# A change to a kernel

A Trainium2 kernel in Tile for eight cores. Each change is traced through the code before it is run; then its result is given, and at the end why.

## The inputs

From the reference program:

~~~python
kernel_name = 'mk_macaron_d1_jaxref_r8_fdc081'
_drawn_inputs = setup_float32
def setup_float32(seed: int=0):
    np.random.seed(seed)
    _w = jnp.asarray
    def _L0_attn_setup():
        import jax, jax.numpy as jnp
        import numpy as np
        EMBED_DIM = 128
        NUM_HEADS = 16
        HEAD_DIM = EMBED_DIM // NUM_HEADS
        MASKED = True
        key = jax.random.key(0)
        ks = jax.random.split(key, 9)
        B, S, E = (4, 256, EMBED_DIM)
        sc = 1.0 / np.sqrt(E)
        return {'x': jax.random.normal(ks[0], (B, S, E), jnp.float32), 'wq': jax.random.normal(ks[1], (E, E), jnp.float32) * sc, 'bq': jax.random.normal(ks[2], (E,), jnp.float32) * 0.02, 'wk': jax.random.normal(ks[3], (E, E), jnp.float32) * sc, 'bk': jax.random.normal(ks[4], (E,), jnp.float32) * 0.02, 'wv': jax.random.normal(ks[5], (E, E), jnp.float32) * sc, 'bv': jax.random.normal(ks[6], (E,), jnp.float32) * 0.02, 'wo': jax.random.normal(ks[7], (E, E), jnp.float32) * sc, 'bo': jax.random.normal(ks[8], (E,), jnp.float32) * 0.02}
    _L0_attn_in = _L0_attn_setup()
    def _L0_ffn_setup():
        import jax, jax.numpy as jnp
        import numpy as np
        N_EXP = 8
        TOP_K = 2
        CAPACITY_FACTOR = 1.25
        key = jax.random.key(0)
        ks = jax.random.split(key, 5)
        B, T, D = (4, 128, 128)
        H = 4 * D
        E = N_EXP
        x = jax.random.normal(ks[0], (B, T, D), jnp.float32)
        gate_w = jax.random.normal(ks[1], (D, E), jnp.float32) * 0.02
        c_fc = jax.random.normal(ks[2], (E, D, H), jnp.float32) * 0.02
        fc_bias = jnp.zeros((E, 1, H), jnp.float32)
        c_proj = jax.random.normal(ks[3], (E, H, D), jnp.float32) * 0.02
        proj_bias = jnp.zeros((E, 1, D), jnp.float32)
        return dict(x=x, gate_w=gate_w, c_fc=c_fc, fc_bias=fc_bias, c_proj=c_proj, proj_bias=proj_bias)
    _L0_ffn_in = _L0_ffn_setup()
    _d = {'L0_attn_x': _L0_attn_in['x'], 'L0_attn_wq': _L0_attn_in['wq'], 'L0_attn_bq': _L0_attn_in['bq'], 'L0_attn_wk': _L0_attn_in['wk'], 'L0_attn_bk': _L0_attn_in['bk'], 'L0_attn_wv': _L0_attn_in['wv'], 'L0_attn_bv': _L0_attn_in['bv'], 'L0_attn_wo': _L0_attn_in['wo'], 'L0_attn_bo': _L0_attn_in['bo'], 'L0_ffn_gate_w': _L0_ffn_in['gate_w'], 'L0_ffn_c_fc': _L0_ffn_in['c_fc'], 'L0_ffn_fc_bias': _L0_ffn_in['fc_bias'], 'L0_ffn_c_proj': _L0_ffn_in['c_proj'], 'L0_ffn_proj_bias': _L0_ffn_in['proj_bias']}
    _x0 = _d['L0_attn_x']
    _d['L0_attn_x'] = jax.random.normal(jax.random.fold_in(jax.random.key(0), 1), (4, 1024, 128), dtype=_x0.dtype)
    del _x0
    return _d
def setup_float32(seed=0):
    import zlib
    import numpy as np
    out = dict(_drawn_inputs(seed))
    spreads = {'L0_ffn_fc_bias': (0.0, 0.452), 'L0_ffn_proj_bias': (0.0, 0.1)}
    factors = {'L0_attn_bq': 8.0, 'L0_attn_bk': 8.0, 'L0_attn_bo': 2.694}
    for name, (base, spread) in spreads.items():
        noise = np.random.default_rng([zlib.crc32(name.encode()), seed]).standard_normal(out[name].shape)
        drawn = base * np.exp(spread * noise) if base else spread * noise
        out[name] = jnp.asarray(drawn.astype(out[name].dtype))
    for name, factor in factors.items():
        out[name] = (out[name] * factor).astype(out[name].dtype)
    return out
def setup_inputs():
    return {k: jnp.asarray(v).astype(jnp.bfloat16) for k, v in setup_float32(0).items()}
~~~

## The kernel

This version passes the check below. Lines that stand in the diff are not repeated here, as marked.

~~~python
import numpy as np
import ml_dtypes
import concourse.bass as bass
import concourse.tile as tile
from concourse import mybir
from concourse.kernels.custom_comms.operand import DstId, remote_transfer
from concourse.kernels.custom_comms.subchip_allgather import plan
from concourse.libnrt import PhysicalAddress, get_dma_mask_from_physical
BF = mybir.dt.bfloat16
F32 = mybir.dt.float32
AF = mybir.ActivationFunctionType
ALU = mybir.AluOpType
AX = mybir.AxisListType
CHIP = [list(range(8))]
CAP = 1280.0
EPS = 1e-5
SCALE = float(1.0 / np.sqrt(8.0))
def input_shard_spec():
    return {"L0_attn_x": (("core_a", "core_b"), None, None)}
def _consts():
    bf = ml_dtypes.bfloat16
    i = np.arange(128)
    c = np.arange(64)
    per = np.zeros((8, 128, 64 + 128 + 8), np.float32)
    big = float(ml_dtypes.finfo(bf).max)
    for r in range(8):
        p, b = r % 2, r // 2
        m = np.zeros((128, 64), np.float32)
        m[:64] = c[:64, None] <= c[None, :]
        m[64:] = c[:64, None] <= c[None, :] - 1 + p
        per[r, :, 0:64] = m * big
        per[r, :, 64:192] = i[:, None] < i[None, :] + p
        per[r, :, 192:200] = (np.arange(8) // 2 < b)[None, :]
    sh = np.zeros((128, 128 * 3 + 16), np.float32)
    sh[:, 0:128] = np.eye(128)
    sh[:, 128:256] = np.eye(128)
    sh[127, 128:256] -= 1.0
    sh[:, 256:384] = i[:, None] < i[None, :]
    sh[:, 384:400] = i[:, None] // 8 == np.arange(16)[None, :]
    return per.astype(bf), sh.astype(bf)
def kernel(tc, ins, outs):
    from contextlib import ExitStack
    with ExitStack() as st:
        _kernel(tc, ins, outs[0], st)
def _kernel(tc, ins, out, st):
    nc = tc.nc
    v, s, t, g = nc.vector, nc.scalar, nc.tensor, nc.gpsimd
    P = 128
    HALF = ((0, 1), (2, 3))
    per_np, sh_np = _consts()
# ... lines 51 to 357 stand in the diff
                    es = wk.tile([P, 1024], BF, name="es", tag="es", bufs=4)
# ... lines 359 to 369 stand in the diff
                        t.matmul(
# ... lines 371 to 424 stand in the diff
~~~

## The check

Each version is built for the chip and then run in the instruction-level simulator with its race detector on. The run must end, and the outputs must be finite and agree with the reference within bounds. A version can fail by a data race, a semaphore race, a deadlock, NaN or inf, wrong values, a read of memory that it has not written, or a refusal by the build. The simulator fills memory that was never written with NaN and refuses most reads of bytes that still belong to an earlier tile. Tile gives a tile its slot at its first write; tiles of one tag take their slots in the order in which the code first writes them, while other ready work may be reordered; a deadlock over slots is found when the kernel is built. The race detector takes semaphore waits and drains, with what follows from them, as order. Queue order serves between TensorE's matmuls and transposes, except in the row-tile case below; on another engine it does not order a compute instruction's write after an earlier compute instruction's read, whatever the distance. It also counts as data races, when nothing orders them, two engines on one PSUM bank and 32-partition quadrant, reads included; two matmuls from different row tiles of one tiling mode into one bank and quadrant; and two Pool instructions in which different Q7 cores both read or both write the same 16 partitions, the cores being counted from each operand's start partition. A wait on an engine's compute instruction covers its earlier compute instructions. Most reads of SBUF or PSUM bytes last written under another tensor's name are refused, padding included.

## Change 1, to the kernel above

~~~diff
--- before.py
+++ after.py
@@ -51,307 +51,380 @@
     per_d = nc.inline_tensor(per_np, name="percore")
     sh_d = nc.inline_tensor(sh_np, name="shconst")
     pid = nc.sync.partition_id()
+    vpid, tpid = v.partition_id(), t.partition_id()
     cp = st.enter_context(tc.sbuf_pool(name="cp", bufs=1))
-    Gs = [[cp.tile([P, 8, 32], BF, name=f"G{k}{h}") for h in (0, 1)] for k in (0, 1)]
+    GA = cp.tile([P, 8, 64], BF, name="GA")
+    GB = [cp.tile([P, 8, 32], BF, name=f"GB{h}") for h in (0, 1)]
     ko = [cp.tile([P, 2, 256], BF, name=f"ko{h}") for h in (0, 1)]
-    every = [cp.tile([P, 8, 256], BF, name=f"every{h}") for h in (0, 1)]
+    every = [cp.tile([P, 2, 8, 128], BF, name=f"every{h}") for h in (0, 1)]
     cc = st.enter_context(
-        tc.collective(
-            replica_groups=CHIP, shared_outs=[x[:] for x in (*Gs[0], *Gs[1], *ko, *every)], sems=7))
+        tc.collective(replica_groups=CHIP, shared_outs=[x[:] for x in (GA, *GB, *ko, *every)], sems=7))
     wk = st.enter_context(tc.sbuf_pool(name="wk", bufs=2))
     ps = st.enter_context(tc.psum_pool(name="ps", bufs=3))
+    st.enter_context(tc.manual_schedule())
     def big(nm):
         return ps.tile([P, 2, 512], F32, name=nm, tag="big", bufs=3)
     def small(nm, shape=(P, 512), dt=F32, tag="small"):
         return ps.tile(list(shape), dt, name=nm, tag=tag, bufs=1)
-    xt = cp.tile([P, 4, 128], BF, name="xt")
-    xv = ins["L0_attn_x"][0].rearrange("(j i q) d -> i j q d", j=4, i=128, q=2)
-    nc.sync.dma_start(out=xt[:], in_=xv[:, :, bass.ds(pid % 2, 1), :].rearrange("i j q d -> i j (q d)"))
+    xf = cp.tile([P, 4, 2, 128], BF, name="xf")
+    nc.sync.dma_start(out=xf[:], in_=ins["L0_attn_x"][0].rearrange("(j i q) d -> i j q d", j=4, i=128, q=2))
     sh = cp.tile([P, 400], BF, name="sh")
-    s.dma_start(out=sh[:], in_=sh_d[:, :])
     W1r = [cp.tile([P, 2, 512], BF, name=f"w1r{k}") for k in range(4)]
     W1 = cp.tile([P, 8, 512], BF, name="w1")
     W2 = [cp.tile([P, 2, 4, 128], BF, name=f"w2_{k}") for k in range(4)]
     gw = cp.tile([P, 8], BF, name="gw")
-    s.dma_start(out=W1r[0][:], in_=ins["L0_ffn_c_fc"][0:2].rearrange("e d h -> d e h"))
+    per = cp.tile([P, 200], BF, name="per")
+    b2 = cp.tile([P, 128], BF, name="b2")
+    bcol = cp.tile([P, 3], BF, name="bcol")
+    bo2 = cp.tile([P, 128], BF, name="bo2")
+    borow = cp.tile([1, 128], BF, name="borow")
+    wraw = cp.tile([P, 4, 128], BF, name="wraw")
+    def load_w1(q, k):
+        q.dma_start(out=W1r[k][:], in_=ins["L0_ffn_c_fc"][2 * k : 2 * k + 2].rearrange("e d h -> d e h"))
+    s.dma_start(out=sh[:], in_=sh_d[:, :])
+    load_w1(nc.sync, 0)
     s.dma_start(out=gw[:], in_=ins["L0_ffn_gate_w"][:, :])
+    load_w1(nc.sync, 1)
     s.dma_start(out=W1[127:128, :, :], in_=ins["L0_ffn_fc_bias"][:, :, :].rearrange("e o h -> o e h"))
-    per = cp.tile([P, 200], BF, name="per")
-    for k in (1, 2, 3):
-        (nc.sync, s)[k % 2].dma_start(out=W1r[k][:], in_=ins["L0_ffn_c_fc"][2 * k : 2 * k + 2].rearrange("e d h -> d e h"))
+    load_w1(s, 2)
+    load_w1(nc.sync, 3)
     nc.sync.dma_start(out=per[:], in_=per_d[bass.ds(pid, 1), :, :].rearrange("o p f -> (o p) f"))
     for k in range(4):
         nc.sync.dma_start(
             out=W2[k][:], in_=ins["L0_ffn_c_proj"][2 * k : 2 * k + 2].rearrange("e (p c) d -> p e c d", c=4))
     ident, drop, tri, hmask = sh[:, 0:128], sh[:, 128:256], sh[:, 256:384], sh[:, 384:400]
     cmask, ptri, earl = per[:, 0:64], per[:, 64:192], per[:, 192:200]
-    b2 = cp.tile([P, 128], BF, name="b2")
-    g.memset(b2[:], 0.0)
-    bcol = cp.tile([P, 3], BF, name="bcol")
-    bo2 = cp.tile([P, 128], BF, name="bo2")
-    borow = cp.tile([1, 128], BF, name="borow")
-    wraw = cp.tile([P, 4, 128], BF, name="wraw")
-    mhalf = cp.tile([P, 4], F32, name="mhalf")
-    g.memset(mhalf[:], -0.5)
+    warm = cp.tile([P, 2], F32, name="warm")
+    g.memset(warm[:], 0.0)
     iota8 = cp.tile([P, 8], F32, name="iota8")
     g.iota(iota8[:], pattern=[[1, 8]], base=0, channel_multiplier=0, allow_small_or_imprecise_dtypes=True)
-    warm = cp.tile([P, 1], F32, name="warm")
-    s.activation(out=warm[:], in_=mhalf[:, 0:1], func=AF.Gelu)
-    ones = cp.tile([P, 128], BF, name="ones")
-    g.memset(ones[:], 1.0)
-    zeros = cp.tile([P, 288], BF, name="zeros")
+    s.activation(out=warm[:, 1:2], in_=warm[:, 0:1], func=AF.Gelu)
     gwf = cp.tile([P, 8], BF, name="gwf")
-    g.memset(gwf[:], 0.0)
+    v.memset(gwf[:], 0.0)
     fxT = [cp.tile([P, 256], BF, name=f"fxT{h}") for h in (0, 1)]
     for h in (0, 1):
-        g.memset(fxT[h][:], 1.0)
-    def layernorm(src, dst, js, tag):
-        n = len(js)
-        stt = wk.tile([P, n, 6], F32, name="bst", tag="bst" + tag)
-        mv = wk.tile([P, n, 2], F32, name="mv", tag="mv" + tag)
-        for k, j in enumerate(js):
-            v.bn_stats(out=stt[:, k, :], in_=src[:, j, :])
-            v.bn_aggr(out=mv[:, k, :], in_=stt[:, k, :])
-        ve = wk.tile([P, n], F32, name="ve", tag="ve" + tag)
-        v.tensor_scalar(out=ve[:], in0=mv[:, :, 1], scalar1=EPS, scalar2=None, op0=ALU.add)
-        rs = wk.tile([P, n], F32, name="rs", tag="rs" + tag)
-        g.tensor_tensor(out=rs[:], in0=ve[:], in1=mhalf[:, 0:n], op=ALU.pow)
-        for k, j in enumerate(js):
-            v.tensor_scalar(
-                out=dst[:, j, :], in0=src[:, j, :], scalar1=mv[:, k, 0:1], scalar2=rs[:, k : k + 1],
-                op0=ALU.subtract, op1=ALU.mult,
-            )
-    def transposed(src, js, dst, rows=128):
+        v.memset(fxT[h][:], 1.0)
+    ones = cp.tile([P, 128], BF, name="ones")
+    v.memset(ones[:], 1.0)
+    zeros = cp.tile([P, 288], BF, name="zeros")
+    v.memset(zeros[:], 0.0)
+    wb = cp.tile([P, 4, 128], BF, name="wb")
+    g.memset(wb[:], 0.0)
+    g.memset(b2[:], 0.0)
+    g.memset(bo2[:], 0.0)
+    vA = [cp.tile([P, 4, 16, 9], BF, name=f"vA{h}") for h in (0, 1)]
+    esp = [cp.tile([P, 4, 256], BF, name=f"esp{k}") for k in range(4)]
+    esq = cp.tile([P, 16, 128], BF, name="esq")
+    for h in (0, 1):
+        v.memset(vA[h][:, :, :, 8:9], 1.0)
+    for x in esp:
+        v.memset(x[:, :, 0:64], 0.0)
+    v.memset(esq[:, :, 0:64], 0.0)
+    class Norm:
+        def __init__(self, src, dst, js, tag):
+            self.src, self.dst, self.js, self.tag = src, dst, js, tag
+        def stats(self):
+            n = len(self.js)
+            stt = wk.tile([P, n, 6], F32, name="bst", tag="bst" + self.tag)
+            self.mv = wk.tile([P, n, 2], F32, name="mv", tag="mv" + self.tag)
+            self.rs = wk.tile([P, n], F32, name="rs", tag="rs" + self.tag)
+            for k, j in enumerate(self.js):
+                v.bn_stats(out=stt[:, k, :], in_=self.src(j))
+            for k, j in enumerate(self.js):
+                v.bn_aggr(out=self.mv[:, k, :], in_=stt[:, k, :])
+            g.tensor_scalar(out=self.rs[:], in0=self.mv[:, :, 1], scalar1=EPS, scalar2=-0.5, op0=ALU.add, op1=ALU.pow)
+        def apply(self):
+            for k, j in enumerate(self.js):
+                v.tensor_scalar(
+                    out=self.dst[:, j, :], in0=self.src(j), scalar1=self.mv[:, k, 0:1], scalar2=self.rs[:, k : k + 1],
+                    op0=ALU.subtract, op1=ALU.mult,
+                )
+    def transpose2(src, js):
         pt = small("pt", (P, 256), BF)
         for k, j in enumerate(js):
             t.transpose(pt[:, 128 * k : 128 * (k + 1)], src[:, j, :], ident)
-        v.tensor_copy(out=dst, in_=pt[0:rows, 0 : 128 * len(js)])
+        return pt
+    HALF = ((0, 1), (2, 3))
     class Ffn:
-        def __init__(self, nm, k):
-            self.nm = nm
-            self.G, self.sems = Gs[k], (cc.sems[2 * k], cc.sems[2 * k + 1])
+        def __init__(self, nm, src, pieces):
+            self.nm, self.src, self.pieces = nm, src, pieces
             self.xn = cp.tile([P, 4, 128], BF, name=nm + "xn", tag="ffnxn")
-            self.xT = fxT
-            self.oh = [cp.tile([P, 2, 16], BF, name=f"{nm}oh{h}") for h in (0, 1)]
+            self.ln = [Norm(src, self.xn, HALF[h], "f") for h in (0, 1)]
+            self.oh = [cp.tile([P, len(js), 16], BF, name=f"{nm}oh{k}") for k, (_, _, js) in enumerate(pieces)]
+            self.base = [cp.tile([P, 24], BF, name=f"{nm}base{k}") for k in range(len(pieces))]
             self.ohw = cp.tile([P, 4, 16], F32, name=nm + "ohw", tag="ffnohw")
             self.W = cp.tile([P, 4, 8], F32, name=nm + "W", tag="ffnW")
-            self.base = [cp.tile([P, 24], BF, name=f"{nm}base{h}") for h in (0, 1)]
-            self.wb = cp.tile([P, 4, 128], BF, name=nm + "wb", tag="ffnwb")
             self.WT = cp.tile([P, 512], BF, name=nm + "WT", tag="ffnWT")
-        def norm(self, src, h):
-            layernorm(src, self.xn, HALF[h], "f")
-            transposed(self.xn, HALF[h], self.xT[h][0:127, :], 127)
-        def route(self, h):
-            lg = small("lg", (P, 2, 8))
-            for k in (0, 1):
-                t.matmul(lg[:, k, :], lhsT=self.xT[h][:, 128 * k : 128 * k + 128], rhs=gwf[:], start=True, stop=True)
-            ls = wk.tile([P, 2, 8], F32, name="ls", tag="ls")
-            v.tensor_copy(out=ls[:], in_=lg[:])
-            mx = wk.tile([P, 2, 8], F32, name="mx", tag="mx")
-            ix = wk.tile([P, 2, 8], mybir.dt.uint32, name="ix", tag="ix")
-            for k in (0, 1):
-                v.max(out=mx[:, k, :], in_=ls[:, k, :])
-                v.max_index(out=ix[:, k, :], in_max=mx[:, k, :], in_values=ls[:, k, :])
-            ixf = wk.tile([P, 4], F32, name="ixf", tag="ixf")
-            v.tensor_copy(out=ixf[:].rearrange("p (a b) -> p a b", a=2), in_=ix[:, :, 0:2])
-            ohv = self.oh[h][:].rearrange("p j (k e) -> p (j k) e", k=2)
+            self.hT = [[None] * 8, [None] * 8]
+            self.lg = {}
+            self.op = {}
+        def tr(self, h):
+            self.pt = transpose2(self.xn, HALF[h])
+        def evac(self, h):
+            v.tensor_copy(out=fxT[h][0:127, :], in_=self.pt[0:127, :])
+        def gate(self, k, js):
+            n = len(self.pieces[k][2])
+            if k not in self.lg:
+                self.lg[k] = small("lg", (P, n, 8))
+            for j in js:
+                t.matmul(
+                    self.lg[k][:, j - self.pieces[k][2][0], :], lhsT=fxT[j // 2][:, 128 * (j % 2) : 128 * (j % 2) + 128],
+                    rhs=gwf[:], start=True, stop=True)
+        def route(self, k):
+            G, sem, js = self.pieces[k]
+            n = len(js)
+            ls = wk.tile([P, n, 8], F32, name="ls", tag=f"ls{n}")
+            v.tensor_copy(out=ls[:], in_=self.lg[k][:])
+            mx = wk.tile([P, n, 8], F32, name="mx", tag=f"mx{n}")
+            ix = wk.tile([P, n, 8], mybir.dt.uint32, name="ix", tag=f"ix{n}")
+            for a in range(n):
+                v.max(out=mx[:, a, :], in_=ls[:, a, :])
+            for a in range(n):
+                v.max_index(out=ix[:, a, :], in_max=mx[:, a, :], in_values=ls[:, a, :])
+            ixf = wk.tile([P, 2 * n], F32, name="ixf", tag=f"ixf{n}")
+            v.tensor_copy(out=ixf[:].rearrange("p (a b) -> p a b", b=2), in_=ix[:, :, 0:2])
+            ohv = self.oh[k][:].rearrange("p j (k e) -> p (j k) e", k=2)
             v.tensor_tensor(
-                out=ohv, in0=iota8[:, None, :].to_broadcast([P, 4, 8]),
-                in1=ixf[:, :, None].to_broadcast([P, 4, 8]), op=ALU.is_equal,
+                out=ohv, in0=iota8[:, None, :].to_broadcast([P, 2 * n, 8]),
+                in1=ixf[:, :, None].to_broadcast([P, 2 * n, 8]), op=ALU.is_equal,
             )
-            d = wk.tile([P, 2], F32, name="d", tag="d")
+            self.inc = cc.remote_dma_broadcast_einops(
+                G[:], self.oh[k][:].rearrange("p j f -> p (j f)"), remote_sem=sem, repeat="R p f -> S p R f")
+            d = wk.tile([P, n], F32, name="d", tag=f"d{n}")
             v.tensor_tensor(out=d[:], in0=mx[:, :, 0], in1=mx[:, :, 1], op=ALU.subtract)
-            th = wk.tile([P, 2], F32, name="th", tag="th")
-            s.activation(out=th[:], in_=d[:], func=AF.Tanh, scale=0.5)
-            pw = wk.tile([P, 2, 2], F32, name="pw", tag="pw")
+            self.d = d
+        def probs(self, k):
+            n = len(self.pieces[k][2])
+            j0 = self.pieces[k][2][0]
+            th = wk.tile([P, n], F32, name="th", tag=f"th{n}")
+            s.activation(out=th[:], in_=self.d[:], func=AF.Tanh, scale=0.5)
+            pw = wk.tile([P, n, 2], F32, name="pw", tag=f"pw{n}")
             g.tensor_scalar(out=pw[:, :, 0], in0=th[:], scalar1=0.25, scalar2=0.25, op0=ALU.mult, op1=ALU.add)
             g.tensor_scalar(out=pw[:, :, 1], in0=th[:], scalar1=-0.25, scalar2=0.25, op0=ALU.mult, op1=ALU.add)
             g.tensor_tensor(
-                out=self.ohw[:, 2 * h : 2 * h + 2, :].rearrange("p j (k e) -> p (j k) e", k=2), in0=ohv,
-                in1=pw[:].rearrange("p j k -> p (j k)")[:, :, None].to_broadcast([P, 4, 8]), op=ALU.mult)
-        def send(self, h):
-            self.inc = cc.remote_dma_broadcast_einops(
-                self.G[h][:], self.oh[h][:].rearrange("p j f -> p (j f)"), remote_sem=self.sems[h], repeat="R p f -> S p R f")
-            cc.wait_inc(self.sems[h], self.inc, acquire=[self.G[h][:]])
-        def counts(self, h):
-            gm = wk.tile([P, 8, 32], BF, name="gm", tag="gm")
-            G = self.G[h]
-            v.tensor_tensor(out=gm[:], in0=G[:], in1=earl[:, :, None].to_broadcast([P, 8, 32]), op=ALU.mult)
-            with nc.allow_low_precision("counts up to 16 are exact in bf16"):
-                v.tensor_reduce(out=self.base[h][:, 0:16], in_=gm[:].rearrange("p r (j f) -> p f r j", j=2), axis=AX.XY, op=ALU.add)
+                out=self.ohw[:, j0 : j0 + n, :].rearrange("p j (k e) -> p (j k) e", k=2),
+                in0=self.oh[k][:].rearrange("p j (k e) -> p (j k) e", k=2),
+                in1=pw[:].rearrange("p j k -> p (j k)")[:, :, None].to_broadcast([P, 2 * n, 8]), op=ALU.mult)
+        def counts(self, k):
+            G, sem, js = self.pieces[k]
+            n = len(js)
+            cc.wait_inc(sem, self.inc, acquire=[G[:]])
+            gm = wk.tile([P, 8, 16 * n], BF, name="gm", tag=f"gm{n}")
+            v.tensor_tensor(out=gm[:], in0=G[:], in1=earl[:, :, None].to_broadcast([P, 8, 16 * n]), op=ALU.mult)
+            with nc.allow_low_precision("counts up to 32 are exact in bf16"):
                 v.tensor_reduce(
-                    out=self.base[h][:, 16:24], in_=G[:].rearrange("p r (j f) -> p f r j", j=2)[:, 0:8], axis=AX.XY, op=ALU.add)
+                    out=self.base[k][:, 16:24], in_=G[:].rearrange("p r (j f) -> p f r j", j=n)[:, 0:8], axis=AX.XY, op=ALU.add)
+                v.tensor_reduce(out=self.base[k][:, 0:16], in_=gm[:].rearrange("p r (j f) -> p f r j", j=n), axis=AX.XY, op=ALU.add)
         def ranks(self):
             rk = small("rk", (P, 4, 16))
             first = True
-            for h in (0, 1):
-                t.matmul(rk[:, :, :], lhsT=ones[:], rhs=self.base[h][:, None, 0:16].to_broadcast([P, 4, 16]), start=first, stop=False)
-                first = False
-                t.matmul(rk[:, :, 8:16], lhsT=ones[:], rhs=self.base[h][:, None, 16:24].to_broadcast([P, 4, 8]), start=False, stop=False)
-                own = self.oh[h]
-                peer = self.G[h][:].rearrange("p (b q) f -> p b q f", q=2)[:, bass.ds(tpid // 2, 1), bass.ds(1 - tpid % 2, 1), :]
-                peer = peer.rearrange("p b q (j f) -> p (b q j) f", j=2)
-                for src, tr in ((own[:], tri), (peer, ptri)):
-                    t.matmul(rk[:, 2 * h : 2 * h + 2, :], lhsT=tr, rhs=src, start=False, stop=False)
-                    for k in (0, 1):
-                        j = 2 * h + k
+            for k, (G, sem, js) in enumerate(self.pieces):
+                n, j0 = len(js), js[0]
+                peer = G[:].rearrange("p (b q) f -> p b q f", q=2)[:, bass.ds(tpid // 2, 1), bass.ds(1 - tpid % 2, 1), :]
+                peer = peer.rearrange("p b q (j f) -> p (b q j) f", j=n)
+                for src, tr in ((self.oh[k][:], tri), (peer, ptri)):
+                    if first:
+                        t.matmul(rk[:, :, :], lhsT=ones[:], rhs=zeros[:, 0:64].rearrange("p (j f) -> p j f", j=4), start=True, stop=False)
+                        first = False
+                    t.matmul(rk[:, j0 : j0 + n, :], lhsT=tr, rhs=src, start=False, stop=False)
+                    for a, j in enumerate(js):
                         if j < 3:
                             t.matmul(
-                                rk[:, j + 1 : 4, :], lhsT=ones[:], rhs=src[:, k : k + 1, :].to_broadcast([P, 3 - j, 16]),
+                                rk[:, j + 1 : 4, :], lhsT=ones[:], rhs=src[:, a : a + 1, :].to_broadcast([P, 3 - j, 16]),
                                 start=False, stop=False)
-            t.matmul(rk[:, :, :], lhsT=ones[:], rhs=zeros[:, 0:64].rearrange("p (j f) -> p j f", j=4), start=False, stop=True)
+            for k in range(len(self.pieces)):
+                t.matmul(rk[:, :, 8:16], lhsT=ones[:], rhs=self.base[k][:, None, 16:24].to_broadcast([P, 4, 8]), start=False, stop=False)
+                t.matmul(
+                    rk[:, :, :], lhsT=ones[:], rhs=self.base[k][:, None, 0:16].to_broadcast([P, 4, 16]), start=False,
+                    stop=k == len(self.pieces) - 1)
             kw = wk.tile([P, 4, 16], F32, name="kw", tag="kw")
             v.scalar_tensor_tensor(out=kw[:], in0=rk[:], scalar=CAP, in1=self.ohw[:], op0=ALU.is_lt, op1=ALU.mult)
             v.tensor_tensor(out=self.W[:], in0=kw[:, :, 0:8], in1=kw[:, :, 8:16], op=ALU.add)
-        def bias(self):
-            g.tensor_copy(out=self.wb[:, :, 0:8], in_=self.W[:])
+            g.tensor_copy(out=wb[:, :, 0:8], in_=self.W[:])
+        def bias(self, acc):
             wt = small("wt", (P, 512), BF)
             for j in range(4):
-                t.transpose(wt[:, 128 * j : 128 * j + 128], self.wb[:, j, :], ident)
+                t.transpose(wt[:, 128 * j : 128 * j + 128], wb[:, j, :], ident)
             v.tensor_copy(out=self.WT[:], in_=wt[:])
+        def bias_add(self, h, acc):
+            bp = small("bp", (P, 2, 128))
+            for k, j in enumerate(HALF[h]):
+                t.matmul(bp[:, k, :], lhsT=self.WT[:, 128 * j : 128 * j + 128], rhs=b2[:], start=True, stop=True)
+            v.tensor_tensor(out=acc[:, 2 * h : 2 * h + 2, :], in0=bp[:], in1=acc[:, 2 * h : 2 * h + 2, :], op=ALU.add)
         def up(self, h, e):
             hp = big("hp")
             hv = hp[:].rearrange("p a b -> p (a b)")
             for c in range(4):
                 t.matmul(
                     hv[:, 256 * c : 256 * c + 256], lhsT=W1[:, e, :].rearrange("d (p c) -> d c p", c=4)[:, c, :],
-                    rhs=self.xT[h][:], start=True, stop=True,
+                    rhs=fxT[h][:], start=True, stop=True,
                 )
             hT = cp.tile([P, 4, 256], BF, name="hT", tag=f"hT{h}", bufs=8)
             s.activation(out=hT[:].rearrange("p c n -> p (c n)"), in_=hv, func=AF.Gelu)
-            return hT
-        def init(self, h, src, acc):
-            bp = small("bp", (P, 2, 128))
-            for k, j in enumerate(HALF[h]):
-                t.matmul(bp[:, k, :], lhsT=self.WT[:, 128 * j : 128 * j + 128], rhs=b2[:], start=True, stop=True)
-            v.tensor_tensor(out=acc[:, 2 * h : 2 * h + 2, :], in0=bp[:], in1=src[:, 2 * h : 2 * h + 2, :], op=ALU.add)
-        def down(self, h, e, hT, acc, dst=None):
-            op = small("op", (P, 2, 128), tag=("cx", "small")[e % 2])
+            self.hT[h][e] = hT
+        def down(self, h, e, op):
+            hT = self.hT[h][e]
             for k in (0, 1):
                 for c in range(4):
                     t.matmul(
                         op[:, k, :], lhsT=hT[:, c, 128 * k : 128 * k + 128], rhs=W2[e // 2][:, e % 2, c, :],
                         start=c == 0, stop=c == 3)
+            self.op[h, e] = op
+        def add(self, h, e, acc, dst=None):
+            op = self.op.pop((h, e))
             for k in (0, 1):
                 j = HALF[h][k]
                 v.scalar_tensor_tensor(
                     out=(acc if dst is None else dst)[:, j, :], in0=op[:, k, :], scalar=self.W[:, j, e : e + 1],
-                    in1=acc[:, j, :], op0=ALU.mult, op1=ALU.add,
+                    in1=self.src(j) if e == 0 else acc[:, j, :], op0=ALU.mult, op1=ALU.add,
                 )
-    tpid = t.partition_id()
+        def both(self, h, e, acc, dst=None):
+            op = small("op", (P, 2, 128), tag=("cx", "small")[e % 2])
+            self.down(h, e, op)
+            self.add(h, e, acc, dst)
+            if e == 3:
+                self.bias_add(h, acc)
     acc1 = cp.tile([P, 4, 128], F32, name="acc1")
     acc2 = cp.tile([P, 4, 128], F32, name="acc2")
+    acc3 = cp.tile([P, 4, 128], F32, name="acc3")
     fin = cp.tile([P, 4, 128], BF, name="fin")
-    f1 = Ffn("f1", 0)
-    f1.norm(xt, 0)
-    def w1prep(e):
+    f1 = Ffn("f1", lambda j: xf[:, j, bass.ds(vpid % 2, 1), :].rearrange("p q d -> p (q d)"), [(GA, cc.sems[0], (0, 1, 2, 3))])
+    def w1prep(k, eng):
         wp = big("wp")
-        t.matmul(wp[:, 0, :], lhsT=drop, rhs=W1r[e // 2][:, e % 2, :], start=True, stop=True)
-        if e % 2 == 0:
-            s.activation(out=W1[0:127, e, :], in_=wp[0:127, 0, :], func=AF.Copy)
+        for a in (0, 1):
+            t.matmul(wp[:, a, :], lhsT=drop, rhs=W1r[k][:, a, :], start=True, stop=True)
+        if eng is s:
+            s.activation(out=W1[0:127, 2 * k : 2 * k + 2, :], in_=wp[0:127, :, :], func=AF.Copy)
         else:
-            v.tensor_copy(out=W1[0:127, e, :], in_=wp[0:127, 0, :])
-    gp = small("gp", (P, 8))
+            for a in (0, 1):
+                v.tensor_copy(out=W1[0:127, 2 * k + a, :], in_=wp[0:127, a, :])
+    f1.ln[0].stats()
+    f1.ln[1].stats()
+    w1prep(0, s)
+    f1.ln[0].apply()
+    gp = small("gp", (P, 8), tag="cx")
     t.matmul(gp[:], lhsT=drop, rhs=gw[:], start=True, stop=True)
     v.tensor_copy(out=gwf[0:127, :], in_=gp[0:127, :])
-    w1prep(0)
+    f1.ln[1].apply()
+    f1.tr(0)
+    w1prep(1, s)
+    f1.evac(0)
+    f1.up(0, 0)
+    f1.tr(1)
+    f1.evac(1)
+    w1prep(2, s)
+    f1.up(0, 1)
+    f1.gate(0, (0, 1, 2, 3))
     f1.route(0)
-    f1.norm(xt, 1)
-    w1prep(1)
-    hTs = [[], []]
-    hTs[0].append(f1.up(0, 0))
-    f1.route(1)
-    f1.send(0)
-    f1.send(1)
-    for e in range(2, 8):
-        w1prep(e)
-        hTs[0].append(f1.up(0, e - 1))
-    hTs[0].append(f1.up(0, 7))
-    g.memset(zeros[:], 0.0)
-    g.memset(f1.wb[:], 0.0)
-    g.memset(bo2[:], 0.0)
+    f1.probs(0)
+    f1.up(0, 2)
+    w1prep(3, v)
+    hm = cp.tile([P, 16, 64], BF, name="hm")
+    g.tensor_copy(out=hm[:], in_=hmask[:, :, None].to_broadcast([P, 16, 64]))
+    for e in range(3, 8):
+        f1.up(0, e)
     for k, nm in enumerate(("wq", "wk", "wv", "wo")):
-        s.dma_start(out=wraw[:, k, :], in_=ins["L0_attn_" + nm][:, :])
+        nc.sync.dma_start(out=wraw[:, k, :], in_=ins["L0_attn_" + nm][:, :])
     nc.sync.dma_start(out=b2[0:8, :], in_=ins["L0_ffn_proj_bias"][:, :, :].rearrange("e o d -> (e o) d"))
     for k, nm in enumerate(("bq", "bk", "bv")):
         nc.sync.dma_start(out=bcol[:, k : k + 1], in_=ins["L0_attn_" + nm][:].rearrange("(p o) -> p o", o=1))
     nc.sync.dma_start(out=borow[:], in_=ins["L0_attn_bo"][:].rearrange("(o d) -> o d", o=1))
-    for h in (0, 1):
-        f1.counts(h)
+    f1.up(1, 0)
+    f1.up(1, 1)
+    f1.counts(0)
     f1.ranks()
-    f1.bias()
-    f1.init(0, xt, acc1)
-    for e in range(8):
-        hTs[1].append(f1.up(1, e))
-        f1.down(0, e, hTs[0][e], acc1)
+    f1.both(0, 0, acc1)
+    f1.up(1, 2)
+    f1.both(0, 1, acc1)
+    f1.bias(acc1)
+    f1.both(0, 2, acc1)
+    f1.up(1, 3)
+    f1.both(0, 3, acc1)
+    f1.both(0, 4, acc1)
+    f1.up(1, 4)
     WT = cp.tile([P, 4, 128], BF, name="WT")
     pw_ = small("pw", (P, 512), BF)
     for k in range(4):
         t.transpose(pw_[:, 128 * k : 128 * k + 128], wraw[:, k, :], ident)
+    f1.both(0, 6, acc1)
     v.tensor_copy(out=WT[:].rearrange("p k d -> p (k d)"), in_=pw_[:])
-    pb = small("pbo", (P, 128))
-    t.matmul(pb[0:1, :], lhsT=bcol[:, 2:3], rhs=WT[:, 3, :], start=True, stop=True)
-    v.tensor_tensor(out=bo2[0:1, :], in0=pb[0:1, :], in1=borow[:], op=ALU.add)
+    f1.both(0, 5, acc1)
+    f1.up(1, 5)
+    f1.both(0, 7, acc1)
     xn2 = cp.tile([P, 4, 128], BF, name="xn2")
     kT = [cp.tile([P, 4, 2, 64], BF, name=f"kT{h}") for h in (0, 1)]
-    vA = [cp.tile([P, 4, 16, 9], BF, name=f"vA{h}") for h in (0, 1)]
     qs = [cp.tile([P, 256], BF, name=f"qs{h}") for h in (0, 1)]
     qm = [cp.tile([P, 16, 256], BF, name=f"qm{h}") for h in (0, 1)]
-    esp = [cp.tile([P, 4, 256], BF, name=f"esp{k}") for k in (0, 1)]
-    esq = cp.tile([P, 16, 128], BF, name="esq")
-    for x in (*vA, *esp, esq):
-        g.memset(x[:], 1.0 if x in vA else 0.0)
-    def qkv(h):
-        layernorm(acc1, xn2, HALF[h], "a")
-        transposed(xn2, HALF[h], ko[h][:, 0, :])
+    kx = [cp.tile([P, 4, 2, 64], BF, name=f"kx{h}") for h in (0, 1)]
+    ln2 = [Norm(lambda j: acc1[:, j, :], xn2, HALF[h], "a") for h in (0, 1)]
+    held = {}
+    def a_tr(h):
+        held["pt"] = transpose2(xn2, HALF[h])
+    def a_own(h):
+        v.tensor_copy(out=ko[h][:, 0, :], in_=held["pt"][:])
         for arm in tc.SwitchCoreId([mybir.EngineType.Pool], n=128):
             me = plan(2, 0)[arm.pa.phys]
             (w,) = [w for w in me.writes if w.dst != me.phys]
             pa = PhysicalAddress.from_phys(w.dst)
             mask = get_dma_mask_from_physical(me.phys, w.dst)
             cc.remote_dma(
-                ko[h][:, 1, :], ko[h][:, 0, :], remote_sem=cc.sems[4 + h], pid=pa.pnc, routing_id=pa.rid, dma_engine_mask=mask)
-        cc.wait_inc(cc.sems[4 + h], 16, acquire=[ko[h][:, 1, :]])
-        qp = small("qp", (P, 256))
-        t.matmul(qp[:], lhsT=WT[:, 0, :], rhs=ko[h][:, 0, :], start=True, stop=True)
-        v.tensor_scalar(out=qs[h][:], in0=qp[:], scalar1=bcol[:, 0:1], scalar2=None, op0=ALU.add)
-        for m in range(16):
-            (v, g)[m % 2].tensor_scalar(out=qm[h][:, m, :], in0=qs[h][:], scalar1=hmask[:, m : m + 1], scalar2=None, op0=ALU.mult)
-        for q in (0, 1):
-            kp = small("kp", (P, 256))
-            t.matmul(kp[:], lhsT=WT[:, 1, :], rhs=ko[h][:, q, :], start=True, stop=True)
-            v.tensor_scalar(
-                out=kT[h][:, :, q, :], in0=kp[:].rearrange("p (t c) -> p t c", t=4), scalar1=bcol[:, 1:2],
-                scalar2=None, op0=ALU.add)
-        kx = wk.tile([P, 4, 2, 64], BF, name="kx", tag="kx")
-        for q in (0, 1):
-            (g, v)[q].tensor_copy(out=kx[:, :, q, :], in_=ko[h][:, q, :].rearrange("p (t c) -> p t c", t=4))
+                ko[h][:, 1, :], ko[h][:, 0, :], remote_sem=cc.sems[3 + h], pid=pa.pnc, routing_id=pa.rid, dma_engine_mask=mask)
+        g.tensor_copy(out=kx[h][:, :, 0, :], in_=ko[h][:, 0, :].rearrange("p (t c) -> p t c", t=4))
+    def k_evac(h, q, src, eng):
+        dst = kT[h][:, :, q, :]
+        src = src.rearrange("p (t c) -> p t c", t=4)
+        if eng is s:
+            s.activation(out=dst, in_=src, func=AF.Identity, bias=bk32[:])
+        else:
+            v.tensor_scalar(out=dst, in0=src, scalar1=bcol[:, 1:2], scalar2=None, op0=ALU.add)
+    def a_q(h, eng):
+        qk = small("qk", (P, 2, 256))
+        t.matmul(qk[:, 0, :], lhsT=WT[:, 0, :], rhs=ko[h][:, 0, :], start=True, stop=True)
+        t.matmul(qk[:, 1, :], lhsT=WT[:, 1, :], rhs=ko[h][:, 0, :], start=True, stop=True)
+        v.tensor_scalar(out=qs[h][:], in0=qk[:, 0, :], scalar1=bcol[:, 0:1], scalar2=None, op0=ALU.add)
+        k_evac(h, 0, qk[:, 1, :], eng)
+    def a_qm(h, c):
+        v.tensor_tensor(
+            out=qm[h][:, 4 * c : 4 * c + 4, :].rearrange("p m (t c) -> p m t c", t=4),
+            in0=qs[h][:, None, :].to_broadcast([P, 4, 256]).rearrange("p m (t c) -> p m t c", t=4),
+            in1=hm[:, 4 * c : 4 * c + 4, None, :].to_broadcast([P, 4, 4, 64]), op=ALU.mult)
+    def a_peer(h, eng):
+        cc.wait_inc(cc.sems[3 + h], 16, acquire=[ko[h][:, 1, :]])
+        kp = small("kp", (P, 256))
+        t.matmul(kp[:], lhsT=WT[:, 1, :], rhs=ko[h][:, 1, :], start=True, stop=True)
+        v.tensor_copy(out=kx[h][:, :, 1, :], in_=ko[h][:, 1, :].rearrange("p (t c) -> p t c", t=4))
+        k_evac(h, 1, kp[:], eng)
+    def a_v(h):
         vp = small("vp", (P, 4, 128))
         for b in range(4):
-            t.matmul(vp[:, b, :], lhsT=kx[:, b, :, :].rearrange("p q c -> p (q c)"), rhs=WT[:, 2, :], start=True, stop=True)
+            t.matmul(vp[:, b, :], lhsT=kx[h][:, b, :, :].rearrange("p q c -> p (q c)"), rhs=WT[:, 2, :], start=True, stop=True)
         v.tensor_copy(
             out=vA[h][:, :, :, 0:8].rearrange("p b h d -> p (b h) d"), in_=vp[:].rearrange("p b (h d) -> p (b h) d", h=16))
-    def attend(h):
-        cx = small("cx", (P, 2, 16, 9), tag="cx")
-        t.matmul(cx[:].rearrange("p a h d -> p (a h d)"), lhsT=ones[:], rhs=zeros[:], start=True, stop=False)
-        flip = 0
-        nb = 4 * (h + 1)
-        for tb in range(nb):
-            diag = tb // 4 == h
-            c0 = 64 * (tb % 4) if diag else 0
-            n = 256 - c0
-            per_bank = {256: 2, 192: 2, 128: 4, 64: 8}[n]
-            nh = 2 * per_bank
-            for h0 in range(0, 16, nh):
+    def packs(h):
+        out = []
+        for g8 in (0, 1):
+            for tb in range(4 * h + 3):
+                c0 = max(0, 64 * (tb - 4 * h))
+                nh = {0: 4, 64: 4, 128: 8}[c0]
+                out += [(tb, c0, h0, nh) for h0 in range(8 * g8, 8 * g8 + 8, nh)]
+        return out + [(4 * h + 3, 192, 0, 16)]
+    LAG = 2
+    def attend(h, bg):
+        pk = packs(h)
+        evs = []
+        cx = None
+        for p in range(len(pk) + LAG):
+            if p < len(pk):
+                tb, c0, h0, nh = pk[p]
+                n, pb = 256 - c0, nh // 2
                 sp = big("sp")
                 for a in (0, 1):
-                    hs = h0 + a * per_bank
                     t.matmul(
-                        sp[:, a, 0 : per_bank * n].rearrange("p (x c) -> p x c", x=per_bank),
-                        lhsT=kT[tb // 4][:, tb % 4, :, :].rearrange("p q c -> p (q c)"), rhs=qm[h][:, hs : hs + per_bank, c0:256], start=True, stop=True)
+                        sp[:, a, 0 : pb * n].rearrange("p (x c) -> p x c", x=pb),
+                        lhsT=kT[tb // 4][:, tb % 4, :, :].rearrange("p q c -> p (q c)"),
+                        rhs=qm[h][:, h0 + a * pb : h0 + a * pb + pb, c0:256], start=True, stop=True)
                 if n == 192:
-                    ev, pad = esp[flip][:], 64
-                    flip ^= 1
+                    ev, pad = esp[p % 4][:], 64
                 elif n == 64:
                     ev, pad = esq[:], 64
                 else:
@@ -359,11 +432,21 @@
                     ev, pad = es[:].rearrange("p (h c) -> p h c", c=n), 0
                 s.activation(
                     out=ev[:, :, pad : pad + n].rearrange("p (a x) c -> p a x c", a=2),
-                    in_=sp[:, :, 0 : per_bank * n].rearrange("p a (x c) -> p a x c", x=per_bank), func=AF.Exp, scale=SCALE)
-                if diag:
+                    in_=sp[:, :, 0 : pb * n].rearrange("p a (x c) -> p a x c", x=pb), func=AF.Exp, scale=SCALE)
+                if tb // 4 == h:
                     v.tensor_tensor(
                         out=ev[:, :, pad : pad + 64], in0=ev[:, :, pad : pad + 64],
                         in1=cmask[:, None, :].to_broadcast([P, nh, 64]), op=ALU.min)
+                evs.append((ev, pad))
+            for f in bg.get(p, ()):
+                f()
+            if p >= LAG:
+                if cx is None:
+                    cx = small("cx", (P, 2, 16, 9), tag="cx")
+                    held["cx"] = cx
+                    t.matmul(cx[:].rearrange("p a h d -> p (a h d)"), lhsT=ones[:], rhs=zeros[:], start=True, stop=False)
+                tb, c0, h0, nh = pk[p - LAG]
+                ev, pad = evs[p - LAG]
                 for x in range(nh):
                     for qt in range(c0 // 128, 2):
                         lo = 128 * qt - c0 + pad
@@ -371,54 +454,135 @@
                             cx[:, qt, h0 + x, :], lhsT=ev[:, x, lo : lo + 128], rhs=vA[tb // 4][:, tb % 4, h0 + x, :],
                             start=False, stop=False)
         t.matmul(cx[:].rearrange("p a h d -> p (a h d)"), lhsT=ones[:], rhs=zeros[:], start=False, stop=True)
-        return cx
-    def post(h, cx):
+    def p_norm(h):
+        cv = held["cx"][:].rearrange("p a h d -> p (a h) d")
         ri = wk.tile([P, 32], F32, name="ri", tag="ri")
-        cv = cx[:].rearrange("p a h d -> p (a h) d")
         v.reciprocal(out=ri[:], in_=cv[:, :, 8])
         cn = wk.tile([P, 2, 128], BF, name="cn", tag="cn")
         v.tensor_tensor(
             out=cn[:].rearrange("p a (h d) -> p (a h) d", h=16), in0=cv[:, :, 0:8], in1=ri[:, :, None].to_broadcast([P, 32, 8]), op=ALU.mult)
+        held["cn"] = cn
+    def p_tr(h):
+        pt = transpose2(held["cn"], (0, 1))
         cT = wk.tile([P, 256], BF, name="cT", tag="cT")
-        transposed(cn, (0, 1), cT[:])
+        v.tensor_copy(out=cT[:], in_=pt[:])
+        held["cT"] = cT
+    def p_out(h):
         xp = small("xp", (P, 2, 128))
         for k in (0, 1):
-            t.matmul(xp[:, k, :], lhsT=cT[:, 128 * k : 128 * k + 128], rhs=WT[:, 3, :], start=True, stop=False)
+            t.matmul(xp[:, k, :], lhsT=held["cT"][:, 128 * k : 128 * k + 128], rhs=WT[:, 3, :], start=True, stop=False)
             t.matmul(xp[:, k, :], lhsT=ones[:], rhs=bo2[:], start=False, stop=True)
         v.tensor_tensor(out=acc2[:, 2 * h : 2 * h + 2, :], in0=xp[:], in1=acc1[:, 2 * h : 2 * h + 2, :], op=ALU.add)
-    qkv(0)
-    f1.init(1, xt, acc1)
-    for e in range(8):
-        f1.down(1, e, hTs[1][e], acc1)
-    qkv(1)
-    f2 = Ffn("f2", 1)
-    g.memset(f2.wb[:], 0.0)
-    for h in (0, 1):
-        cx = attend(h)
-        post(h, cx)
-        f2.norm(acc2, h)
-        f2.route(h)
-        f2.send(h)
-        f2.counts(h)
-    hTs = [[f2.up(0, e) for e in range(8)], []]
+    bk32 = cp.tile([P, 1], F32, name="bk32")
+    g.tensor_copy(out=bk32[:], in_=bcol[:, 1:2])
+    ops = {}
+    def dB(e):
+        if e % 4 == 0:
+            ops[e // 4] = big("opB")
+        f1.down(1, e, ops[e // 4][:].rearrange("p a b -> p (a b)")[:, 256 * (e % 4) : 256 * (e % 4) + 256].rearrange("p (k d) -> p k d", k=2))
+    def sB(e):
+        f1.add(1, e, acc1)
+    ln2[0].stats()
+    f1.up(1, 6)
+    f1.up(1, 7)
+    s.activation(out=warm[:, 1:2], in_=warm[:, 0:1], func=AF.Exp)
+    for e in range(2):
+        dB(e)
+        sB(e)
+    ln2[0].apply()
+    a_tr(0)
+    dB(2)
+    sB(2)
+    a_own(0)
+    dB(3)
+    a_q(0, s)
+    sB(3)
+    a_qm(0, 0)
+    dB(4)
+    dB(5)
+    a_peer(0, s)
+    sB(4)
+    a_qm(0, 1)
+    dB(6)
+    dB(7)
+    sB(5)
+    a_v(0)
+    pb = small("pbo", (P, 128))
+    t.matmul(pb[0:1, :], lhsT=bcol[:, 2:3], rhs=WT[:, 3, :], start=True, stop=True)
+    v.tensor_tensor(out=bo2[0:1, :], in0=pb[0:1, :], in1=borow[:], op=ALU.add)
+    f1.bias_add(1, acc1)
+    sB(6)
+    sB(7)
+    attend(0, {
+        0: [lambda: ln2[1].stats()],
+        1: [lambda: a_qm(0, 2)],
+        2: [lambda: a_qm(0, 3), lambda: ln2[1].apply(), lambda: a_tr(1)],
+        3: [lambda: a_own(1)],
+        4: [lambda: a_q(1, v)],
+        5: [lambda: a_qm(1, 0)],
+        6: [lambda: a_peer(1, v), lambda: a_v(1)],
+        8: [lambda: a_qm(1, 1)],
+        9: [lambda: a_qm(1, 2)],
+        10: [lambda: a_qm(1, 3)],
+    })
+    f2 = Ffn("f2", lambda j: acc2[:, j, :], [(GB[h], cc.sems[1 + h], HALF[h]) for h in (0, 1)])
+    p_norm(0)
+    attend(1, {
+        1: [lambda: p_tr(0)],
+        2: [lambda: p_out(0)],
+        3: [lambda: f2.ln[0].stats()],
+        5: [lambda: f2.ln[0].apply(), lambda: f2.tr(0)],
+        6: [lambda: f2.evac(0)],
+        7: [lambda: f2.gate(0, HALF[0])],
+        8: [lambda: f2.route(0)],
+        9: [lambda: f2.probs(0)],
+        14: [lambda: f2.counts(0)],
+        27: [lambda: f2.up(0, 0)],
+        28: [lambda: f2.up(0, 1)],
+    })
+    p_norm(1)
+    f2.up(0, 2)
+    p_tr(1)
+    p_out(1)
+    f2.ln[1].stats()
+    f2.up(0, 3)
+    f2.ln[1].apply()
+    f2.tr(1)
+    f2.up(0, 4)
+    f2.evac(1)
+    f2.gate(1, HALF[1])
+    f2.up(0, 5)
+    f2.route(1)
+    f2.probs(1)
+    for e in (6, 7):
+        f2.up(0, e)
+    for e in range(3):
+        f2.up(1, e)
+    f2.counts(1)
     f2.ranks()
-    f2.bias()
-    f2.init(0, acc2, acc2)
-    f2.init(1, acc2, acc2)
-    for e in range(8):
-        hTs[1].append(f2.up(1, e))
-        f2.down(0, e, hTs[0][e], acc2, dst=fin if e == 7 else None)
+    f2.both(0, 0, acc3)
+    f2.up(1, 3)
+    f2.both(0, 1, acc3)
+    f2.bias(acc3)
+    f2.up(1, 4)
+    f2.both(0, 2, acc3)
+    f2.up(1, 5)
+    f2.both(0, 3, acc3)
+    f2.up(1, 6)
+    f2.both(0, 4, acc3)
+    f2.up(1, 7)
+    for e in (5, 6, 7):
+        f2.both(0, e, acc3, dst=fin if e == 7 else None)
+    ov = out.rearrange("b (j i q) d -> j i b (q d)", j=4, i=128, q=2)
     def store(h):
         inc = cc.remote_dma_broadcast_einops(
-            every[h][:], fin[:, 2 * h : 2 * h + 2, :].rearrange("p j d -> p (j d)"), remote_sem=cc.sems[6], repeat="R p f -> S p R f")
-        return inc
-    ov = out.rearrange("b (j i q) d -> b q i j d", j=4, i=128, q=2)
+            every[h][:].rearrange("p j r d -> p r j d"), fin[:, 2 * h : 2 * h + 2, :], remote_sem=cc.sems[5 + h],
+            repeat="R p j d -> S p R j d")
+        cc.wait_inc(cc.sems[5 + h], inc, acquire=[every[h][:]])
+        for k, j in enumerate(HALF[h]):
+            nc.sync.dma_start(out=ov[j], in_=every[h][:, k, :, :].rearrange("p (b q) d -> p b (q d)", q=2))
     for e in range(8):
-        f2.down(1, e, hTs[1][e], acc2, dst=fin if e == 7 else None)
-    for h in (0, 1):
-        inc = store(h)
-    cc.wait_inc(cc.sems[6], 2 * inc, acquire=[every[0][:], every[1][:]])
-    for r in range(8):
-        for h in (0, 1):
-            (nc.sync, s)[r % 2].dma_start(
-                out=ov[r // 2, r % 2][:, 2 * h : 2 * h + 2, :], in_=every[h][:, r, :].rearrange("p (j d) -> p j d", j=2))
+        f2.both(1, e, acc3, dst=fin if e == 7 else None)
+        if e == 1:
+            store(0)
+    store(1)
~~~

### Trace

1. The hunks, in order.
 - Setup: `GA` [128,8,64] and `GB[h]` replace `Gs`. `every[h]` becomes [128,2,8,128]. `manual_schedule()` is entered. `xf` holds both parities and is indexed by `vpid % 2`.
 - Constants: pads and ones are set early; `esp` has four tiles; `wb` and `warm` are shared.
 - `Norm` and `Ffn` are split into small steps. `pieces` carry the gather buffer, semaphore and block list. The bias is added after e==3, and `src` enters at e==0.
 - `w1prep` works on expert pairs. `gp` moves to tag `cx`.
 - Attention: `hm` mask product, `qk` with two products, `kx` per half, `bk32`, packs with `LAG = 2`, and a background table `bg`.
 - Tail: `opB` holds four experts' products in one `big` tile, `acc3` is new, and stores go per half on sems 5 and 6.

2. PSUM space. `big` is 2×512 fp32, so 2 banks, times 3 slots gives 6. `small` and `cx` take one bank each, so 8 in all. The largest `small` tiles, `vp` (4×128 fp32) and `qk` (2×256 fp32), are 2 KiB. This fits exactly.

3. SBUF. The large parts are `hT` 16×2048 = 32 KiB, `qm` 16 KiB, `every`, `W1r`, `W1`, `W2`, `esp` and `es` at 8 KiB each, `acc1` to `acc3` 6 KiB, `esq` 4 KiB. With the remaining tiles the sum is near 140 KiB, far below the roughly 208 KiB that the Trainium skill (SBUF) calls usable.

4. Does a fixed order lock the single `small` slot? The tiles whose reader stands apart from the writer are the risk. `f1.tr(0)` is followed by `w1prep(1, s)` (big) and then `evac(0)`; no `small` lies between. `pw_` is followed by `f1.both(0, 6, acc1)`, whose tag is `("cx", "small")[6 % 2]` = `cx`, then by the copy of `pw_`, and only then by `both(0, 5)` on `small`. `a_tr(0)`, `dB(2)`, `sB(2)`, `a_own(0)`: `dB` uses `big`. In `attend(0)` the order is `a_tr(1)` at 2, `a_own(1)` at 3, `a_q` at 4. In `attend(1)`, `p_tr` copies at once, `tr(0)` at 5 is drained at 6, and `gate` at 7 is drained by `route` at 8. `f2.tr(1)` to `evac(1)` holds only `up(0,4)`. Every reader precedes the next writer.

5. Tag `cx`. `gp` is copied at once. The even `both` products are read in the same call. `attend(0)` first writes its `cx` at p=2, and `p_norm(0)` reads it before `attend(1)` writes the next one at its p=2. `p_norm(1)` precedes `f2.both(0,0)`. This closes too.

6. Tag `big`. `opB` for e=0..3 lives until `sB(3)`, the second from `dB(4)` to `sB(7)`. `up(1,6)` and `up(1,7)` come before them, and no `sp` starts until `sB(7)` is written. At most two slots are held, with three present.

7. Does packing four experts in `opB` lose sums? e=0 takes flat columns 0..255, e=1 256..511 in bank 0, e=2 and 3 bank 1. Each k chain runs c=0..3 without another chain in between. The Trainium skill (PSUM) says `first_mm` clears bits, not data, so finished sums remain. VectorE's `sB(2)` reads bank 1 while `dB(3)` writes there; they are one tensor, and Tile orders two engines on one bank of it. The two readers of `qk`, ACT and DVE, fall under the same ordering.

8. `hT` slots: eight per half. `f1` half 0 is consumed by experts 0,1,2,3,4,6,5,7, all before the first `f2.up(0,0)`. Half 1 is consumed by `dB(0..7)` before `f2.up(1,0)`. `fxT[0]` is rewritten by `f2.evac(0)` after all `f1.up(0,*)`, and `fxT[1]` after `f1.up(1,7)`.

9. Packs by hand. h=0: per group of eight heads, tb0 gives 2, tb1 2, tb2 1, so 10, plus the last makes 11; p runs 0..12. h=1: tb0 to tb3 give 8, tb4 2, tb5 2, tb6 1, so 26 plus 1 is 27; p runs 0..28, so the background keys 27 and 28 are reached. Widths: 2×256, 2×192, 4×128, 8×64, none above 512.

10. Pads. For c0=64, pad=64: qt=0 gives lo=0 and qt=1 lo=128. For c0=192, qt=1 gives lo = 128-192+64 = 0. Columns 0:64 of `esp` and `esq` are zeroed and never rewritten. `esp[p % 4]` for h=0 is used at p=2,3,7,8: slots 2,3,3,0. Slot 3's first reader is at p=5, before p=7. `es` has four slots against a lag of two.

11. Are `qm` chunks present in time? In h=0, p=0 needs heads 0..3 and p=1 heads 4..7, written by `a_qm(0,0)` and `(0,1)`. Heads 8..11 begin at p=5 and 12..15 at p=6, with chunks 2 and 3 written in the background of 1 and 2. All of `qm[1]` is written by p=10 of `attend(0)`. `vA[1]` and `kT[1]` come at p=4 to 6. The mask product has three free dims (m,t,c) on each operand.

12. `cx` accumulates after a start matmul of zeros over all 288 columns, so every column's bit is set. `rk` likewise starts with zeros over 64 columns, then adds own, peer and base terms. The base counts reach 8×4 = 32 per partition, exact in bf16; totals are formed in fp32.

13. Does `self.inc` or `self.d` get overwritten too soon? `f2.route(0)`, `probs(0)`, `counts(0)` (p=14) all precede `route(1)`. Each semaphore carries one exchange: 0 for `GA`, 1 and 2 for `GB`, 3 and 4 for `ko`, 5 and 6 for `every`, seven in all. Each buffer is filled remotely once, so no core can overwrite a peer's unread round. Every send precedes its wait in the same order on all cores.

14. Values. `add` takes `src(j)` at e==0, so `acc1` and `acc3` are written before they are read. `bias` stands before `both(0,2)`, so `WT` is ready for `bias_add` at e==3; half 1 of `f1` gets it after `sB(5)`. `f2` reads `acc2`, which nothing changes later. `fin` is written at e==7.

15. Output: `every[h][:, k]` is [128, 8, 128] with r = 2b+q, and `ov[j]` is [i, b, (q d)]; out row 256j+2i+q matches `xf`. `store(0)` reads `fin` blocks 0 and 1 while only blocks 2 and 3 are written later.

16. New operands. `g.tensor_scalar` with add then pow reads SBUF `mv`, no PSUM. `bk32` is written before `a_q(0, s)`. `vA` column 8 is set by memset and 0:8 by `a_v`. Pool operands all start at partition 0, so each core keeps its own partitions.

17. Weighing. No fault was found. The riskiest new access is the `opB` bank shared by PE writes and DVE reads; Tile's same-tensor bank order closes it. What remains open is whether the helper accepts the permuted `every` view, and the builder under a manual schedule. The forecast is a pass.

Verdict before the run: it passes the check (chance of passing: 77 in 100).

### Result

The version was refused by the build.

~~~text
AssertionError: tensor_scalar on nc.gpsimd: op0=add and op1=pow must each be one of bypass, add, subtract, mult, max, min, is_equal, is_gt, is_ge, is_le, is_lt, the Pool engine's TENSOR_SCALAR op set (neuron-cc: NCC_IXCG966 "Instruction engine check failed (Pool)"; a bit-vector op pair is a Vector-engine-only form there, NCC_IBIR766). not_equal and the bit-vector ops run on nc.vector.tensor_scalar; divide, pow, mod and abs_max on neither engine's tensor_scalar
~~~

## Trying a fix

The message refuses a `tensor_scalar` on `nc.gpsimd` with `op0=add` and `op1=pow`. Only `Norm.stats` issues it: `g.tensor_scalar(out=self.rs[:], ..., scalar2=-0.5, op0=ALU.add, op1=ALU.pow)`. The change fused there what the passing version did in two instructions: an add of `EPS` on VectorE, then `g.tensor_tensor` with `op=ALU.pow` against a tile `mhalf` of -0.5. `add` is in the listed set, `pow` is not, and the message excludes `pow` from VectorE's `tensor_scalar` as well, so a change of engine alone cannot cure it. A repair has to supply the power by an accepted instruction, hence `mhalf` again. The add can stay on Pool, as the change wanted. The other printed Pool `tensor_scalar` calls, in `probs`, use `mult` and `add` only.

~~~diff
--- before.py
+++ after.py
@@ -97,4 +97,6 @@
     warm = cp.tile([P, 2], F32, name="warm")
     g.memset(warm[:], 0.0)
+    mhalf = cp.tile([P, 4], F32, name="mhalf")
+    g.memset(mhalf[:], -0.5)
     iota8 = cp.tile([P, 8], F32, name="iota8")
     g.iota(iota8[:], pattern=[[1, 8]], base=0, channel_multiplier=0, allow_small_or_imprecise_dtypes=True)
@@ -133,5 +135,7 @@
             for k, j in enumerate(self.js):
                 v.bn_aggr(out=self.mv[:, k, :], in_=stt[:, k, :])
-            g.tensor_scalar(out=self.rs[:], in0=self.mv[:, :, 1], scalar1=EPS, scalar2=-0.5, op0=ALU.add, op1=ALU.pow)
+            ve = wk.tile([P, n], F32, name="ve", tag="ve" + self.tag)
+            g.tensor_scalar(out=ve[:], in0=self.mv[:, :, 1], scalar1=EPS, scalar2=None, op0=ALU.add)
+            g.tensor_tensor(out=self.rs[:], in0=ve[:], in1=mhalf[:, 0:n], op=ALU.pow)
         def apply(self):
             for k, j in enumerate(self.js):
~~~

The Pool `tensor_scalar` now carries `add` alone, and the `pow` runs in the `tensor_tensor` form that the passing version built. `mhalf` is written before the first `stats`, `ve` is read by the next instruction, all operands start at partition 0, and the new tiles take only a few bytes per partition. The added lines bring little risk. The build stopped early, so a later refusal may have been hidden: the permuted `every` view, the manual order or the dynamic VectorE operands. Chance of passing: 70 in 100.

The patched version was refused by the build.

~~~text
concourse._compat.FailWithoutRetryException: >3-D strided SBUF views are unsupported: after merging byte-dense free dims the operand must be at most 3-D (the DMA strides are already taken from the N-D view)
~~~

### A second try, on top of the first

The first fault is gone: the new message no longer names `tensor_scalar`, so another fault that it hid now shows. The message names no line. It limits an SBUF view to three dims once byte-dense free dims are merged. `store` passes `every[h][:].rearrange("p j r d -> p r j d")`, shape [128,8,2,128] with element steps 128 for r, 1024 for j and 1 for d. No neighbours there merge, so four dims remain. The other remote operands have at most three, and `fin`'s slice merges to two. Step 17 left that permuted view open. A repair has to send at most three dims and keep each block dense for its output DMA. One broadcast per block into `every[h][:, k, :, :]` does; going back to an r-major `every` would give the output DMAs four dims instead.

~~~diff
--- before.py
+++ after.py
@@ -580,8 +580,9 @@
     ov = out.rearrange("b (j i q) d -> j i b (q d)", j=4, i=128, q=2)
     def store(h):
-        inc = cc.remote_dma_broadcast_einops(
-            every[h][:].rearrange("p j r d -> p r j d"), fin[:, 2 * h : 2 * h + 2, :], remote_sem=cc.sems[5 + h],
-            repeat="R p j d -> S p R j d")
-        cc.wait_inc(cc.sems[5 + h], inc, acquire=[every[h][:]])
+        for k in (0, 1):
+            inc = cc.remote_dma_broadcast_einops(
+                every[h][:, k, :, :], fin[:, 2 * h + k, :], remote_sem=cc.sems[5 + h],
+                repeat="R p f -> S p R f")
+        cc.wait_inc(cc.sems[5 + h], 2 * inc, acquire=[every[h][:]])
         for k, j in enumerate(HALF[h]):
             nc.sync.dma_start(out=ov[j], in_=every[h][:, k, :, :].rearrange("p (b q) d -> p b (q d)", q=2))
~~~

Each destination is now [128,8,128], whose free dims even merge, and the einops text is the one the gather already uses. Two broadcasts on one semaphore with a wait for `2 * inc` stood in the passing version. Both sends of a half precede its wait, and the wait covers the whole of `every[h]` before either output DMA. New risks are the sub-view of a shared tile as a broadcast target and whatever race or slot deadlock the two refusals hid. Chance of passing: 72 in 100.

The patched version passed the check.

The pass confirms both mends together; it was not run on a chip. The patch cures both refusals and keeps the Pool add and the block-major `every`. It gives up the single Pool instruction in `stats` and the single broadcast per half. The second try's "A repair has to" is too strong where it asks for each block to be dense: the version before the change kept an r-major `every` and stored it by one output DMA per core and half.

## Why change 1 failed

Two build rules decide the case, both from the messages. Pool's `tensor_scalar` has a closed set of ops for `op0` and `op1`, and a power lies outside it. The code before the change met that rule by taking the power with `tensor_tensor` against the tile `mhalf`; fusing the two operations removed that protection.

The second rule is that an SBUF view for a DMA may keep at most three strided dims after dense free dims merge. Before the change `every[h]` was [128,8,256] and was passed whole, so its free dims merged. The block-major layout together with a view permuted to r before j broke this. The patched version keeps the layout and pushes one dense block at a time, and the wait counts both pushes. The first refusal hid the second because each ended the build.

On a chip. The build refuses this version, so no program exists and nothing reaches a chip.

The trace in hindsight. Step 16 went wrong: "`g.tensor_scalar` with add then pow reads SBUF `mv`, no PSUM." It tested the operand's memory and never whether the engine accepts the op pair. The removed lines gave the clue: the passing code kept the add in a `tensor_scalar` and used `g.tensor_tensor` with a tile of -0.5 for `pow`, a detour that a fused form would have made needless.

Step 17 left open whether the helper accepts the permuted `every` view, yet forecast a pass. The second run refused the build over a view with too many strided dims, and the patched version, which sends each block by itself, passed. Counting the dims that merge in that view would have settled the doubt. Step 15 checked only the slice that leaves `every` for the output, not the view that fills it.

Step 5's claim that the even `both` products are read in the same call holds, and step 9's 11 and 27 packs recount correctly.

To carry over. When a change fuses two operations into one `tensor_scalar` or moves one to Pool, check each of `op0` and `op1` against that engine's op set for that instruction. A removed constant tile such as `mhalf`, feeding `tensor_tensor`, is a sign that the scalar form may not be allowed. When a change permutes an SBUF view for a DMA, count the dims left after the dense free ones merge; more than three are refused.
